# A change to a kernel

A Trainium2 kernel in raw Bass. Each change is traced through the code before it is run; then its result is given, and at the end why.

## The inputs

From the reference program:

~~~python
kernel_name = 'mk_metaformer_d1_conv_nhwc128_r2_3d5edc'
_drawn_inputs = setup_inputs
def setup_inputs(seed: int=0):
    np.random.seed(seed)
    _w = jnp.asarray
    def _rec_inputs():
        import jax
        import jax.numpy as jnp
        _gk = jax.random.key(seed)
        x = -0.0003972 + 0.9999 * jax.random.normal(jax.random.fold_in(_gk, 1), (1, 160, 160, 64), jnp.float32)
        return x
    x = _rec_inputs()
    def _L0_conv_setup():
        import jax, jax.numpy as jnp
        import numpy as np
        B, N, D, H, DH = (1, 160, 64, 4, 32)
        INNER = H * DH
        key = jax.random.key(seed)
        ks = jax.random.split(key, 7)
        sd = D ** (-0.5)
        return {'pairwise_repr': jax.random.normal(ks[0], (B, N, N, D), dtype=jnp.float32), 'mask': jnp.ones((B, N), dtype=bool), 'Wq': jax.random.normal(ks[1], (D, INNER), dtype=jnp.float32) * sd, 'Wk': jax.random.normal(ks[2], (D, INNER), dtype=jnp.float32) * sd, 'Wv': jax.random.normal(ks[3], (D, INNER), dtype=jnp.float32) * sd, 'Wg': jax.random.normal(ks[4], (D, INNER), dtype=jnp.float32) * sd, 'Wo': jax.random.normal(ks[5], (INNER, D), dtype=jnp.float32) * INNER ** (-0.5), 'Wb': jax.random.normal(ks[6], (D, H), dtype=jnp.float32) * sd}
    _L0_conv_all = _L0_conv_setup()
    _L0_conv_in = {k: v for k, v in _L0_conv_all.items() if k in ('mask', 'Wq', 'Wk', 'Wv', 'Wg', 'Wo', 'Wb')}
    del _L0_conv_all
    def _L0_ffn_setup():
        import jax, jax.numpy as jnp
        import numpy as np
        B, N, D, C, E, K = (8, 4096, 64, 64, 8, 2)
        key = jax.random.key(seed)
        k0, k1, k2 = jax.random.split(key, 3)
        x = jax.random.normal(k0, (B, N, D), dtype=jnp.float32)
        router_w = jax.random.normal(k1, (D, E), dtype=jnp.float32) * 0.05
        router_b = jnp.zeros((E,), dtype=jnp.float32)
        expert_w = jax.random.normal(k2, (E, D, C), dtype=jnp.float32) * (1.0 / np.sqrt(D))
        expert_b = jnp.zeros((E, C), dtype=jnp.float32)
        return {'x': x, 'router_w': router_w, 'router_b': router_b, 'expert_w': expert_w, 'expert_b': expert_b}
    _L0_ffn_all = _L0_ffn_setup()
    _L0_ffn_in = {k: v for k, v in _L0_ffn_all.items() if k in ('router_w', 'router_b', 'expert_w', 'expert_b')}
    del _L0_ffn_all
    return {'x': x, 'L0_conv_mask': _L0_conv_in['mask'], 'L0_conv_Wq': _L0_conv_in['Wq'], 'L0_conv_Wk': _L0_conv_in['Wk'], 'L0_conv_Wv': _L0_conv_in['Wv'], 'L0_conv_Wg': _L0_conv_in['Wg'], 'L0_conv_Wo': _L0_conv_in['Wo'], 'L0_conv_Wb': _L0_conv_in['Wb'], 'L0_ffn_router_w': _L0_ffn_in['router_w'], 'L0_ffn_router_b': _L0_ffn_in['router_b'], 'L0_ffn_expert_w': _L0_ffn_in['expert_w'], 'L0_ffn_expert_b': _L0_ffn_in['expert_b']}
def setup_inputs(seed=0):
    import zlib
    import numpy as np
    out = dict(_drawn_inputs(seed))
    spreads = {'L0_ffn_router_b': (0.0, 0.1), 'L0_ffn_expert_b': (0.0, 0.1)}
    factors = {}
    for name, (base, spread) in spreads.items():
        noise = np.random.default_rng([zlib.crc32(name.encode()), seed]).standard_normal(out[name].shape)
        drawn = base * np.exp(spread * noise) if base else spread * noise
        out[name] = jnp.asarray(drawn.astype(out[name].dtype))
    for name, factor in factors.items():
        out[name] = (out[name] * factor).astype(out[name].dtype)
    return out
~~~

## The kernel

This version passes the check below. Parts that the changes do not touch are left out, as marked.

~~~python
from contextlib import ExitStack
import concourse.bass as bass
from concourse import mybir
ALU = mybir.AluOpType
ACT = mybir.ActivationFunctionType
AX = mybir.AxisListType
F32 = mybir.dt.float32
F16 = mybir.dt.float16
P = 128
N = 160
D = 64
H = 4
DH = 32
E = 8
RG = 4
TG = RG * N
T = TG // P
GROUPS = N // RG
REST = N - P
CH = TG // 2
NT = H + 1
UP = 16.0
SCALE = DH ** -0.5
EPS1, EPS2 = 1e-6, 1e-5
FAR = 1e30
ROOT_D = float(D) ** 0.5
def need(eng, sem, value):
    if isinstance(value, int) and value <= 0:
        return
    eng.wait_ge(sem, value)
def build(nc, x, WqT, WkT, Wv, Wg, Wo, Wb, router_w, router_b, expert_w, expert_b, mask, out):
    with ExitStack() as ctx:
        def sb(name, shape, dt=F32):
            return ctx.enter_context(nc.sbuf_tensor(name, shape, dt))
        def sem(name):
            return ctx.enter_context(nc.semaphore(name))
        ps_scores = [[ctx.enter_context(nc.psum_tensor(f"ps_scores{a}{b}", [P, 512], F32))
                      for b in range(2)] for a in range(2)]
        ps_y = ctx.enter_context(nc.psum_tensor("ps_y", [P, 512], F32))
        ps_pt = ctx.enter_context(nc.psum_tensor("ps_pt", [P, 512], F32))
        ps_o = ctx.enter_context(nc.psum_tensor("ps_o", [P, 512], F32))
        ps_m = ctx.enter_context(nc.psum_tensor("ps_m", [P, 512], F32))
        ps_m16 = ps_m[:].bitcast(F16)
# ... lines 44 to 47 left out
        eps1, eps2 = sb("eps1", [P, T]), sb("eps2", [P, T])
        order = sb("order", [P, T, E])
# ... lines 50 to 57 left out
        rb = sb("rb", [P, T, E])
# ... lines 59 to 78 left out
        xs_mask = [sb(f"xs_mask{a}", [P, TG], F16) for a in range(2)]
        b_stage = [sb(f"b_stage{a}", [P, N]) for a in range(2)]
        xs = [sb(f"xs{a}", [P, TG], F16) for a in range(2)]
        y_hi = [sb(f"y_hi{c}", [P, H, CH], F16) for c in range(2)]
        y_lo = [sb(f"y_lo{c}", [P, H, CH], F16) for c in range(2)]
        v_main = [sb(f"v_main{a}", [P, RG, P]) for a in range(2)]
# ... lines 85 to 91 stand in the diff
        pn_main = [sb(f"pn_main{a}", [P, H, P]) for a in range(2)]
        pn_rest = [sb(f"pn_rest{a}", [P, H, REST]) for a in range(2)]
# ... lines 94 to 96 left out
        og = sb("og", [P, TG])
# ... lines 98 to 100 left out
        xs2 = sb("xs2", [P, T, P], F16)
        lg = sb("lg", [P, T, E])
        rt = sb("rt", [P, 8, T, E])
        rs = sb("rs", [P, 12, T])
        coef = sb("coef", [P, T, E])
        c_stack = sb("c_stack", [P, P], F16)
        c_t = sb("c_t", [P, P], F16)
# ... lines 108 to 115 left out
        wprep, gprod_done, w_ready = sem("wprep"), sem("gprod_done"), sem("w_ready")
        x_loaded = [sem(f"x_loaded{a}") for a in range(2)]
        sq_done, sq2_done = sem("sq_done"), sem("sq2_done")
        lnA, lnP, lnS, hi_ready, lo_ready = sem("lnA"), sem("lnP"), sem("lnS"), sem("hi_ready"), sem("lo_ready")
        t1_done, xs_made, b_done, b_evac = sem("t1_done"), sem("xs_made"), sem("b_done"), sem("b_evac")
        xs_kept = [sem(f"xs_kept{a}") for a in range(2)]
        b_written = [sem(f"b_written{a}") for a in range(2)]
# ... lines 123 to 129 stand in the diff
        g_done, g_evac = sem("g_done"), sem("g_evac")
        av_done, og_done, ogh_done, ogl_done = sem("av_done"), sem("og_done"), sem("ogh_done"), sem("ogl_done")
        wo_done, x1_done = sem("wo_done"), sem("x1_done")
        ln2A, ln2P, ln2S, hi2_ready, lo2_ready = sem("ln2A"), sem("ln2P"), sem("ln2S"), sem("hi2_ready"), sem("lo2_ready")
        t2_done, xs2_done = sem("t2_done"), sem("xs2_done")
        rt_done, lg_done, rt_step, rt_exp = sem("rt_done"), sem("lg_done"), sem("rt_step"), sem("rt_exp")
        c_ready, ct_done, ct_evac = sem("c_ready"), sem("ct_done"), sem("ct_evac")
        e_done, prod_done, mix_step, cb_done, yall_done, res_done = (
            sem("e_done"), sem("prod_done"), sem("mix_step"), sem("cb_done"), sem("yall_done"), sem("res_done"))
        res_stored = [sem(f"res_stored{a}") for a in range(2)]
        x_flat = x.rearrange("a r j d -> (a r j d)")
        out_flat = out.rearrange("a r j d -> (a r j d)")
        b_flat = b_dram.rearrange("r h j -> (r h j)")
        tokens = lambda flat, start: flat[bass.ds(start, TG * D)].rearrange("(p t d) -> p t d", p=P, t=T)
# ... lines 144 to 151 stand in the diff
            step(1, 1, 1, 1, 0)
            pairs_loop(eng, lambda n, a: step(n, a, 1, 1, 1), 2, GROUPS)
# ... lines 154 to 166 stand in the diff
            ld = lambda dst, src: sp.dma_start(dst, src).then_inc(w_loaded, 16)
            for half_ in range(2):
# ... lines 169 to 171 left out
                ld(w_raw[rows, X0:X0 + 512].rearrange("p (e c) -> p e c", e=E), expert_w.rearrange("e d c -> d e c"))
# ... lines 173 to 244 left out
        def _(pool):
# ... lines 246 to 262 left out
            def ln_scale(g, a, sums, step, eps, own):
# ... lines 264 to 274 left out
            def norm_main(g, r):
                a = r % 2
                pool.wait_ge(rinv_done, 4 * g + r + 1)
                need(pool, beta_done, 4 * g + r - 1)
                pool.tensor_tensor(pn_main[a][:], probs[a][:, 0:H, 0:P],
                                   rinv[a][:, 0:H].unsqueeze(2).broadcast_to([P, H, P]), ALU.mult).then_inc(pnm_done, 1)
            def og_low(g, r):
                pool.wait_ge(ogh_done, 4 * g + r + 1)
                pool.tensor_tensor(og_lo[:, N * r:N * r + N], og[:, N * r:N * r + N], og_hi[:, N * r:N * r + N],
                                   ALU.subtract).then_inc(ogl_done, 1)
            def mix(g, t):
                a, b = t % 2, 15 * g + 3 * t
                pool.wait_ge(prod_done, 5 * g + t + 1)
                pool.tensor_tensor(add1[a][:], prod[a][:, 0:4, :], prod[a][:, 4:8, :], ALU.add).then_inc(mix_step, 1)
                pool.wait_ge(mix_step, b + 1)
                pool.tensor_tensor(add2[a][:], add1[a][:, 0:2, :], add1[a][:, 2:4, :], ALU.add).then_inc(mix_step, 1)
                pool.wait_ge(mix_step, b + 2)
                if t == 0:
# ... lines 293 to 313 stand in the diff
            def square(g, a, src_done, sums, own):
                act.wait_ge(src_done, 3 * g + 3)
                need(act, sums, g - 1)
                act.activation(sq[a][:], xc[a][:], ACT.Square).then_inc(own, 1)
            def high(g, a, scaled, transposed, before, own):
                act.wait_ge(scaled, 3 * g + 3)
                need(act, transposed, before)
                act.activation(hl[a][:, :, 0, :], xn[a][:], ACT.Copy, scale=ROOT_D).then_inc(own, 1)
            def make_xs(g, a):
# ... lines 323 to 325 left out
                act.activation(xs[a][:].rearrange("c (p t) -> c t p", t=T),
                               ps_m16[:, 0:TG].rearrange("c (t p) -> c t p", t=T), ACT.Copy).then_inc(xs_made, 1)
            def phase1(n, a, g0, g1, g2):
                if g0: square(n, a, lnA, lnS, sq_done)
                if g2: make_xs(n - 2, a)
                if g1: high(n - 1, 1 - a, lnP, t1_done, n - 2, hi_ready)
# ... lines 332 to 343 stand in the diff
                act.wait_ge(alpha_done, q + 1)
                need(act, av_done, q - 1)
                act.activation(pt_main[a][:, :, 0:P], ps_pt[:].rearrange("j (h i) -> j h i", h=H),
                               ACT.Copy).then_inc(ptm_done, 1)
            def pt_beta(n, r):
                q, a = 4 * n + r, r % 2
                act.wait_ge(beta_done, q + 1)
                act.activation(pt_main[a][:, :, P:N], ps_o[:, N:N + P].rearrange("j (h i) -> j h i", h=H),
                               ACT.Copy).then_inc(ptb_done, 1)
                act.activation(pt_pack[a][:, 0:P], ps_o[:, N + P:N + 2 * P], ACT.Copy).then_inc(ptb_done, 1)
# ... lines 354 to 360 stand in the diff
                act.activation(og_hi[:, N * r:N * r + N], og[:, N * r:N * r + N], ACT.Copy).then_inc(ogh_done, 1)
            def keep_v(n, a):
                act.wait_ge(v_done, n + 1)
                need(act, av_done, 4 * (n - 1))
                act.activation(v_main[a][:], ps_m[:].rearrange("j (r e) -> j r e", r=RG), ACT.Copy,
                               scale=1.0 / UP).then_inc(v_evac, 1)
            def tanh_gate(n, a, c):
                act.wait_ge(g_done, 2 * n + c + 1)
# ... lines 369 to 421 stand in the diff
        @KE.vector
        def _(dve):
            made = [0]
            def prep(ins):
                ins.then_inc(wprep, 1)
# ... lines 427 to 466 left out
            def sum_squares(g, a, squared, scaled, own):
                dve.wait_ge(squared, g + 1)
                need(dve, scaled, 3 * (g - 1))
                dve.tensor_reduce(ln_s[a][:, 2, :], sq[a][:], AX.X, ALU.add).then_inc(own, 1)
            def low(g, a, high_done, own):
                dve.wait_ge(high_done, g + 1)
                dve.scalar_tensor_tensor(out=hl[a][:, :, 1, :], in0=xn[a][:], scalar=ROOT_D, in1=hl[a][:, :, 0, :],
                                         op0=ALU.mult, op1=ALU.subtract).then_inc(own, 1)
            def phase1(n, a, g0, g1, g2):
                if g2: low(n - 2, a, hi_ready, lo_ready)
                if g1: sum_squares(n - 1, 1 - a, sq_done, lnP, lnS)
                if g0:
                    dve.wait_ge(x_loaded[a], 8 * n + 16 - 8 * a)
                    center(n, a, xin, lnA, sq_done, lnP)
# ... lines 481 to 487 stand in the diff
            dve.tensor_tensor(bias_lo[:], bias32[:], bias_hi[:], ALU.subtract).then_inc(b_ready, 1)
            def row_max(n, r, u):
                a, k0, k1 = r % 2, (0, 3)[u], (3, NT)[u]
                i = 8 * n + 2 * r + u
                dve.wait_ge(s_done, i + 1)
# ... lines 493 to 500 stand in the diff
                need(dve, pnm_done, q - 1)
# ... lines 502 to 517 stand in the diff
                dve.wait_ge(g_evac, 2 * n + 2)
                need(dve, ogl_done, q - 3)
                dve.scalar_tensor_tensor(out=og[:, N * r:N * r + N], in0=gate[a][:, N * r:N * r + N], scalar=1.0,
                                         in1=ps_o[:, 0:N], op0=ALU.add, op1=ALU.mult).then_inc(og_done, 1)
            def keep_v_rest(n, a):
                dve.wait_ge(vr_done, n + 1)
                need(dve, av_done, 4 * (n - 1))
                dve.tensor_tensor(v_bd[a][:],
                                  ps_m[:, 0:RG * DH].rearrange("j (r e) -> j r e", r=RG).unsqueeze(2).broadcast_to([P, RG, H, DH]),
                                  headmask[:].unsqueeze(1).unsqueeze(3).broadcast_to([P, RG, H, DH]),
                                  ALU.mult).then_inc(vr_evac, 1)
            def attention_out(g, a):
                dve.wait_ge(wo_done, g + 1)
                dve.wait_ge(x_loaded[a], 8 * GROUPS + 8 * g + 16 - 8 * a)
                need(dve, res_done, g - 1)
                dve.scalar_tensor_tensor(out=x1[a][:], in0=ps_m[:, 0:T * D].rearrange("p (t d) -> p t d", t=T),
                                         scalar=0.5 / UP, in1=xin[a][:], op0=ALU.mult, op1=ALU.add).then_inc(x1_done, 1)
# ... lines 535 to 577 stand in the diff
                                  coef[:, t, :].unsqueeze(2).broadcast_to([P, E, D]), ALU.mult).then_inc(prod_done, 1)
            def finish(g, a):
                dve.wait_ge(cb_done, g + 1)
                dve.wait_ge(mix_step, 15 * g + 15)
                dve.tensor_tensor(yall[:], ps_m[:, 0:T * D].rearrange("p (t d) -> p t d", t=T), ymix[:], ALU.add).then_inc(yall_done, 1)
                dve.wait_ge(yall_done, g + 1)
                need(dve, res_stored[a], 8 * g - 8 * a)
# ... lines 585 to 629 stand in the diff
        @KE.tensor
        def _(pe):
# ... lines 632 to 658 left out
            def y_of(g, c, h, a):
# ... lines 660 to 666 left out
            def scores(n, r, u, a):
# ... lines 668 to 670 left out
                full, part = xs[a][:, N * r:N * r + N], xs_mask[a][:, N * r:N * r + N]
# ... lines 672 to 686 left out
            def alpha(n, r):
                q, a = 4 * n + r, r % 2
                pe.wait_ge(pnm_done, q + 1)
                need(pe, ptm_done, q)
                for h in range(H):
                    last = pe.transpose(ps_pt[:, P * h:P * h + P], pn_main[a][:, h, :], ident[:])
                last.then_inc(alpha_done, 1)
            def beta(n, r):
                q, a = 4 * n + r, r % 2
                pe.wait_ge(pnr_done, 2 * q + 2)
# ... lines 697 to 707 stand in the diff
                pe.wait_ge(v_evac, n + 1)
                pe.wait_ge(vr_evac, n + 1)
                need(pe, og_done, q)
                for h in range(H):
# ... lines 712 to 728 stand in the diff
                        o = ps_m[32 * h:32 * h + 32, DH * r:DH * r + DH]
                        mm(o, lhsT=cols, rhs=w_hi[:, V0 + DH * h:V0 + DH * h + DH], start=True, stop=False)
# ... lines 731 to 760 stand in the diff
                    mm(o, lhsT=og_hi[:, t:TG:T], rhs=w_hi[:, O0:O0 + D], start=True, stop=False)
# ... lines 762 to 833 stand in the diff
            run_steps(pe, step)
# ... lines 835 to 854 left out
~~~

## The check

Each version is built for the chip and then run in the instruction-level simulator with its race detector on. The run must end, and the outputs must be finite and agree with the reference within bounds. A version can fail by a data race, a semaphore race, a deadlock, NaN or inf, wrong values, a read of memory that it has not written, or a refusal by the build. The simulator fills memory that was never written with NaN and refuses most reads of bytes that still belong to an earlier tile.

## Change 1, to the kernel above

~~~diff
--- before.py
+++ after.py
@@ -85,7 +85,6 @@
         v_bd = [sb(f"v_bd{a}", [P, RG, H, DH]) for a in range(2)]
         gate = [sb(f"gate{a}", [P, TG]) for a in range(2)]
         negmax = [sb(f"negmax{a}", [P, NT]) for a in range(2)]
-        nbias = [sb(f"nbias{a}", [P, NT]) for a in range(2)]
         psum_row = [sb(f"psum_row{a}", [P, NT]) for a in range(2)]
         rinv = [sb(f"rinv{a}", [P, NT]) for a in range(2)]
         probs = [sb(f"probs{a}", [P, NT, N]) for a in range(2)]
@@ -123,7 +122,7 @@
         b_loaded, b_ready = sem("b_loaded"), sem("b_ready")
         xs_loaded = [sem(f"xs_loaded{a}") for a in range(2)]
         y_done, yhi_done, ylo_done = sem("y_done"), sem("yhi_done"), sem("ylo_done")
-        s_done, max_done, nb_done, exp_done = sem("s_done"), sem("max_done"), sem("nb_done"), sem("exp_done")
+        s_done, max_done, exp_done = sem("s_done"), sem("max_done"), sem("exp_done")
         rinv_done, pnm_done, pnr_done, tr_done = sem("rinv_done"), sem("pnm_done"), sem("pnr_done"), sem("tr_done")
         alpha_done, beta_done, ptm_done, ptb_done = sem("alpha_done"), sem("beta_done"), sem("ptm_done"), sem("ptb_done")
         v_done, v_evac, vr_done, vr_evac = sem("v_done"), sem("v_evac"), sem("vr_done"), sem("vr_evac")
@@ -144,8 +143,8 @@
         KE = ctx.enter_context(nc.Block())
         def pairs_loop(eng, body, first, end):
             with eng.Fori(0, (end - first) // 2) as i:
-                body(i * 2 + first, 0)
-                body(i * 2 + (first + 1), 1)
+                body(i * 2 + first, first % 2)
+                body(i * 2 + (first + 1), 1 - first % 2)
         N_CONST = 16 + 1 + 2
         def run_phase1(eng, step):
             step(0, 0, 1, 0, 0)
@@ -154,13 +153,16 @@
             step(GROUPS, 0, 0, 1, 1)
             step(GROUPS + 1, 1, 0, 0, 1)
         def run_steps(eng, step):
-            step(0, 0, (1, 0, 0, 1))
-            step(1, 1, (1, 1, 0, 1))
-            pairs_loop(eng, lambda n, a: step(n, a, (1, 1, 1, 1)), 2, GROUPS - 2)
-            step(GROUPS - 2, 0, (1, 1, 1, 1))
-            step(GROUPS - 1, 1, (1, 1, 1, 0))
-            step(GROUPS, 0, (0, 1, 1, 0))
-            step(GROUPS + 1, 1, (0, 0, 1, 0))
+            step(0, 0, (1, 0, 0, 0, 1))
+            step(1, 1, (1, 1, 0, 0, 1))
+            step(2, 0, (1, 1, 1, 0, 1))
+            pairs_loop(eng, lambda n, a: step(n, a, (1, 1, 1, 1, 1)), 3, GROUPS - 1)
+            step(GROUPS - 1, 1, (1, 1, 1, 1, 0))
+            step(GROUPS, 0, (0, 1, 1, 1, 0))
+            step(GROUPS + 1, 1, (0, 0, 1, 1, 0))
+            step(GROUPS + 2, 0, (0, 0, 0, 1, 0))
+        def back(n, r, k, do):
+            return (n, r - k, do[0]) if r >= k else (n - 1, r - k + RG, do[1])
         N_WLOAD = 2 * 5 + 3 + T + 3 * T + 1
         @KE.sync
         def _(sp):
@@ -293,21 +295,17 @@
                     need(pool, yall_done, g)
                 pool.tensor_tensor(ymix[:, t, :], add2[a][:, 0, :], add2[a][:, 1, :], ALU.add).then_inc(mix_step, 1)
             def step(n, a, do):
-                att, wo, ex, _ = do
-                if wo: norm_main(n - 1, 3)
-                if wo: og_low(n - 1, 2)
-                if att: norm_main(n, 0)
-                if wo: og_low(n - 1, 3)
-                if att: norm_main(n, 1)
-                if ex: mix(n - 2, 0)
-                if ex: mix(n - 2, 1)
-                if att: og_low(n, 0)
-                if att: norm_main(n, 2)
-                if ex: mix(n - 2, 2)
-                if ex: mix(n - 2, 3)
-                if ex: mix(n - 2, 4)
-                if wo: ln_scale(n - 1, (a + 1) % 2, ln2S, lo2_ready, eps2, ln2P)
-                if att: og_low(n, 1)
+                att, wo, ex, fin, _ = do
+                for r in range(RG):
+                    if wo: og_low(n - 1, r)
+                    g1, r1, on = back(n, r, 1, do)
+                    if on: norm_main(g1, r1)
+                    if r == 0 and ex: ln_scale(n - 2, a, ln2S, lo2_ready, eps2, ln2P)
+                    if r == 0 and fin: mix(n - 3, 0)
+                    if r == 1 and fin: mix(n - 3, 1)
+                    if r == 1 and fin: mix(n - 3, 2)
+                    if r == 2 and fin: mix(n - 3, 3)
+                    if r == 2 and fin: mix(n - 3, 4)
             run_steps(pool, step)
         @KE.scalar
         def _(act):
@@ -332,12 +330,12 @@
             run_phase1(act, phase1)
             def exp(n, r, u):
                 a, k0, k1 = r % 2, (0, 3)[u], (3, NT)[u]
-                act.wait_ge(nb_done, 8 * n + 2 * r + u + 1)
+                act.wait_ge(max_done, 8 * n + 2 * r + u + 1)
                 need(act, pnm_done, 4 * n + r - 1)
                 need(act, pnr_done, 2 * (4 * n + r - 1))
                 for k in range(k0, k1):
                     e = act.activation(probs[a][:, k, :], ps_scores[a][u][:, (k - k0) * N:(k - k0 + 1) * N], ACT.Exp,
-                                       bias=nbias[a][:, k:k + 1], scale=1.0 / UP, accum_out=psum_row[a][:, k:k + 1])
+                                       bias=negmax[a][:, k:k + 1], accum_out=psum_row[a][:, k:k + 1])
                 e.then_inc(exp_done, 1)
             def pt_alpha(n, r):
                 q, a = 4 * n + r, r % 2
@@ -354,7 +352,7 @@
             def y_high(g, c, h):
                 act.wait_ge(y_done, 8 * g + 4 * c + h + 1)
                 need(act, s_done, 8 * (g - 1) + 4 * (c + 1))
-                act.activation(y_hi[c][:, h, :], ps_y[:, 0:CH], ACT.Copy).then_inc(yhi_done, 1)
+                act.activation(y_hi[c][:, h, :], ps_y[:, 0:CH], ACT.Copy, scale=1.0 / UP).then_inc(yhi_done, 1)
             def og_high(n, r):
                 act.wait_ge(og_done, 4 * n + r + 1)
                 need(act, wo_done, n)
@@ -369,53 +367,43 @@
                 need(act, og_done, 4 * (n - 1))
                 act.activation(gate[a][:, CH * c:CH * c + CH], ps_m[:, 0:CH], ACT.Tanh,
                                scale=0.5 / UP).then_inc(g_evac, 1)
+            def keep_xs2(g):
+                act.wait_ge(t2_done, g + 1)
+                need(act, e_done, 5 * g)
+                act.activation(xs2[:], ps_m16[:, 0:TG].rearrange("c (t p) -> c t p", t=T), ACT.Copy).then_inc(xs2_done, 1)
+            def router_exp(g):
+                act.wait_ge(rt_step, 21 * g + 12)
+                act.activation(rs[:, 5, :], rs[:, 4, :], ACT.Exp, scale=1.0 / UP).then_inc(rt_exp, 1)
+            def keep_coef(g):
+                act.wait_ge(ct_done, g + 1)
+                act.activation(c_t[:], ps_m16[:, 0:P], ACT.Copy).then_inc(ct_evac, 1)
             def step(n, a, do):
-                att, wo, ex, more = do
-                b = 1 - a
-                if att: keep_v(n, a)
-                if att: exp(n, 0, 0)
-                if att: exp(n, 0, 1)
-                if wo: pt_alpha(n - 1, 3)
-                if att: y_high(n, 1, 0)
-                if wo: pt_beta(n - 1, 3)
-                if att: tanh_gate(n, a, 0)
-                if ex: high(n - 2, a, ln2P, t2_done, n - 2, hi2_ready)
-                if wo: og_high(n - 1, 2)
-                if att: y_high(n, 1, 1)
-                if att: tanh_gate(n, a, 1)
-                if ex:
-                    act.wait_ge(t2_done, n - 1)
-                    if not isinstance(n, int) or n > 2:
-                        act.wait_ge(e_done, 5 * (n - 2))
-                    act.activation(xs2[:], ps_m16[:, 0:TG].rearrange("c (t p) -> c t p", t=T), ACT.Copy).then_inc(xs2_done, 1)
-                if att: exp(n, 1, 0)
-                if att: exp(n, 1, 1)
-                if att: pt_alpha(n, 0)
-                if att: y_high(n, 1, 2)
-                if att: pt_beta(n, 0)
-                if wo: og_high(n - 1, 3)
-                if att: y_high(n, 1, 3)
-                if att: exp(n, 2, 0)
-                if att: exp(n, 2, 1)
-                if att: pt_alpha(n, 1)
-                if more: y_high(n + 1, 0, 0)
-                if att: pt_beta(n, 1)
-                if ex:
-                    act.wait_ge(rt_step, 21 * (n - 2) + 12)
-                    act.activation(rs[:, 5, :], rs[:, 4, :], ACT.Exp, scale=1.0 / UP).then_inc(rt_exp, 1)
-                if att: og_high(n, 0)
-                if more: y_high(n + 1, 0, 1)
-                if ex:
-                    act.wait_ge(ct_done, n - 1)
-                    act.activation(c_t[:], ps_m16[:, 0:P], ACT.Copy).then_inc(ct_evac, 1)
-                if att: exp(n, 3, 0)
-                if wo: square(n - 1, b, ln2A, ln2S, sq2_done)
-                if att: exp(n, 3, 1)
-                if att: pt_alpha(n, 2)
-                if more: y_high(n + 1, 0, 2)
-                if att: pt_beta(n, 2)
-                if att: og_high(n, 1)
-                if more: y_high(n + 1, 0, 3)
+                att, wo, ex, fin, more = do
+                for r in range(RG):
+                    g1, r1, on1 = back(n, r, 1, do)
+                    g2, r2, on2 = back(n, r, 2, do)
+                    g3, r3, on3 = back(n, r, 3, do)
+                    if on1: exp(g1, r1, 1)
+                    if r == 0 and att: keep_v(n, a)
+                    if r == 0 and ex: square(n - 2, a, ln2A, ln2S, sq2_done)
+                    if r == 2 and fin: keep_coef(n - 3)
+                    if r == 0 and att: y_high(n, 1, 0)
+                    if r == 1 and att: y_high(n, 1, 3)
+                    if r == 2 and more: y_high(n + 1, 0, 1)
+                    if att: exp(n, r, 0)
+                    if r == 2 and ex: keep_xs2(n - 2)
+                    if on2: pt_alpha(g2, r2)
+                    if r == 0 and att: y_high(n, 1, 1)
+                    if r == 2 and more: y_high(n + 1, 0, 2)
+                    if on2: pt_beta(g2, r2)
+                    if r == 0 and att: tanh_gate(n, a, 0)
+                    if r == 1 and ex: high(n - 2, a, ln2P, t2_done, n - 2, hi2_ready)
+                    if r == 0 and att: y_high(n, 1, 2)
+                    if r == 1 and more: y_high(n + 1, 0, 0)
+                    if r == 2 and more: y_high(n + 1, 0, 3)
+                    if on3: og_high(g3, r3)
+                    if r == 0 and att: tanh_gate(n, a, 1)
+                    if r == 3 and ex: router_exp(n - 2)
             for h in range(H):
                 y_high(0, 0, h)
             run_steps(act, step)
@@ -481,7 +469,7 @@
                 if g2:
                     dve.wait_ge(b_done, n - 1)
                     need(dve, b_written[a], 8 * (n - 2) - 8 * a)
-                    dve.tensor_copy(b_stage[a][:], ps_y[:, 0:N]).then_inc(b_evac, 1)
+                    dve.tensor_scalar(b_stage[a][:], ps_y[:, 0:N], 1.0 / UP, None, ALU.mult).then_inc(b_evac, 1)
             run_phase1(dve, phase1)
             dve.wait_ge(b_loaded, 16 * 5)
             prep(dve.tensor_copy(bias_hi[:], bias32[:]))
@@ -493,8 +481,6 @@
                 dve.tensor_reduce(negmax[a][:, k0:k1],
                                   ps_scores[a][u][:, 0:(k1 - k0) * N].rearrange("i (k j) -> i k j", j=N),
                                   AX.X, ALU.max, negate=True).then_inc(max_done, 1)
-                dve.wait_ge(max_done, i + 1)
-                dve.tensor_scalar(nbias[a][:, k0:k1], negmax[a][:, k0:k1], 1.0 / UP, None, ALU.mult).then_inc(nb_done, 1)
             def norm_rest(n, r):
                 q, a = 4 * n + r, r % 2
                 dve.wait_ge(exp_done, 2 * q + 2)
@@ -502,16 +488,20 @@
                 dve.reciprocal(rinv[a][:], psum_row[a][:]).then_inc(rinv_done, 1)
                 dve.wait_ge(rinv_done, q + 1)
                 need(dve, beta_done, q - 1)
+                need(dve, tr_done, q - 1)
                 dve.tensor_scalar(pn_pack[a][:], probs[a][:, H, :], rinv[a][:, H:NT], None, ALU.mult).then_inc(pnr_done, 1)
                 dve.tensor_tensor(pn_rest[a][:], probs[a][:, 0:H, P:N],
                                   rinv[a][:, 0:H].unsqueeze(2).broadcast_to([P, H, REST]), ALU.mult).then_inc(pnr_done, 1)
+            def turn_rest(n, r):
+                q, a = 4 * n + r, r % 2
                 dve.wait_ge(pnr_done, 2 * q + 1)
                 need(dve, av_done, q - 1)
                 dve.transpose(pt_pack[a][:, P:N], pn_pack[a][:, P:N]).then_inc(tr_done, 1)
             def y_low(g, c, h):
                 i = 8 * g + 4 * c + h
                 dve.wait_ge(yhi_done, i + 1)
-                dve.tensor_tensor(y_lo[c][0:D, h, :], ps_y[0:D, 0:CH], y_hi[c][0:D, h, :], ALU.subtract).then_inc(ylo_done, 1)
+                dve.scalar_tensor_tensor(out=y_lo[c][0:D, h, :], in0=ps_y[0:D, 0:CH], scalar=1.0 / UP,
+                                         in1=y_hi[c][0:D, h, :], op0=ALU.mult, op1=ALU.subtract).then_inc(ylo_done, 1)
             def gated(n, r, a):
                 q = 4 * n + r
                 dve.wait_ge(av_done, q + 1)
@@ -535,43 +525,48 @@
                 dve.wait_ge(x1_done, g + 1)
                 center(g, a, x1, ln2A, sq2_done, ln2P)
             wide = lambda v: v.unsqueeze(2).broadcast_to([P, T, E])
-            def route(g, part):
-                def then(ins, k):
-                    ins.then_inc(rt_step, 1)
-                    dve.wait_ge(rt_step, 21 * g + k)
+            def route(g, steps):
                 L, tt, red = lg[:], dve.tensor_tensor, dve.tensor_reduce
-                if part == 0:
-                    dve.wait_ge(rt_done, g + 1)
-                    tt(L, ps_m[:, 0:T * E].rearrange("p (t e) -> p t e", t=T), rb[:], ALU.add).then_inc(lg_done, 1)
-                    dve.wait_ge(lg_done, g + 1)
-                    then(red(rs[:, 0, :], L, AX.X, ALU.max), 1)
-                    then(tt(rt[:, 0], L, wide(rs[:, 0, :]), ALU.is_equal), 2)
-                    then(tt(rt[:, 1], rt[:, 0], order[:], ALU.mult), 3)
-                    then(red(rs[:, 1, :], rt[:, 1], AX.X, ALU.max), 4)
-                    then(tt(rt[:, 2], rt[:, 1], wide(rs[:, 1, :]), ALU.is_equal), 5)
-                if part == 1:
-                    then(dve.scalar_tensor_tensor(out=rt[:, 3], in0=rt[:, 2], scalar=-FAR, in1=L, op0=ALU.mult, op1=ALU.add), 6)
-                    then(red(rs[:, 2, :], rt[:, 3], AX.X, ALU.max), 7)
-                    then(tt(rt[:, 4], rt[:, 3], wide(rs[:, 2, :]), ALU.is_equal), 8)
-                    then(tt(rt[:, 5], rt[:, 4], order[:], ALU.mult), 9)
-                    then(red(rs[:, 3, :], rt[:, 5], AX.X, ALU.max), 10)
-                    then(tt(rt[:, 6], rt[:, 5], wide(rs[:, 3, :]), ALU.is_equal), 11)
-                    then(tt(rs[:, 4, :], rs[:, 2, :], rs[:, 0, :], ALU.subtract), 12)
-                if part == 2:
-                    dve.wait_ge(rt_exp, g + 1)
-                    then(dve.tensor_scalar(rs[:, 6, :], rs[:, 5, :], 1.0, None, ALU.add), 13)
-                    then(dve.reciprocal(rs[:, 7, :], rs[:, 6, :]), 14)
-                    then(tt(rs[:, 8, :], rs[:, 5, :], rs[:, 7, :], ALU.mult), 15)
-                    then(tt(rt[:, 7], rt[:, 2], wide(rs[:, 7, :]), ALU.mult), 16)
-                    then(tt(rt[:, 0], rt[:, 6], wide(rs[:, 8, :]), ALU.mult), 17)
-                    then(tt(coef[:], rt[:, 7], rt[:, 0], ALU.add), 18)
-                    flat = coef[:].rearrange("p t e -> p (t e)")
-                    then(dve.tensor_copy(c_stack[:, 0:40], flat), 19)
-                    then(tt(c_stack[:, 40:80], flat, c_stack[:, 0:40], ALU.subtract), 20)
-                    then(dve.tensor_copy(c_stack[:, 80:120], c_stack[:, 0:40]), 21)
+                flat = coef[:].rearrange("p t e -> p (t e)")
+                for k in steps:
+                    if k == 0:
+                        dve.wait_ge(rt_done, g + 1)
+                        tt(L, ps_m[:, 0:T * E].rearrange("p (t e) -> p t e", t=T), rb[:], ALU.add).then_inc(lg_done, 1)
+                        continue
+                    if k == 1:
+                        dve.wait_ge(lg_done, g + 1)
+                    else:
+                        dve.wait_ge(rt_step, 21 * g + k - 1)
+                    if k == 13:
+                        dve.wait_ge(rt_exp, g + 1)
+                    if k == 1: i = red(rs[:, 0, :], L, AX.X, ALU.max)
+                    if k == 2: i = tt(rt[:, 0], L, wide(rs[:, 0, :]), ALU.is_equal)
+                    if k == 3: i = tt(rt[:, 1], rt[:, 0], order[:], ALU.mult)
+                    if k == 4: i = red(rs[:, 1, :], rt[:, 1], AX.X, ALU.max)
+                    if k == 5: i = tt(rt[:, 2], rt[:, 1], wide(rs[:, 1, :]), ALU.is_equal)
+                    if k == 6: i = dve.scalar_tensor_tensor(out=rt[:, 3], in0=rt[:, 2], scalar=-FAR, in1=L,
+                                                            op0=ALU.mult, op1=ALU.add)
+                    if k == 7: i = red(rs[:, 2, :], rt[:, 3], AX.X, ALU.max)
+                    if k == 8: i = tt(rt[:, 4], rt[:, 3], wide(rs[:, 2, :]), ALU.is_equal)
+                    if k == 9: i = tt(rt[:, 5], rt[:, 4], order[:], ALU.mult)
+                    if k == 10: i = red(rs[:, 3, :], rt[:, 5], AX.X, ALU.max)
+                    if k == 11: i = tt(rt[:, 6], rt[:, 5], wide(rs[:, 3, :]), ALU.is_equal)
+                    if k == 12: i = tt(rs[:, 4, :], rs[:, 2, :], rs[:, 0, :], ALU.subtract)
+                    if k == 13: i = dve.tensor_scalar(rs[:, 6, :], rs[:, 5, :], 1.0, None, ALU.add)
+                    if k == 14: i = dve.reciprocal(rs[:, 7, :], rs[:, 6, :])
+                    if k == 15: i = tt(rs[:, 8, :], rs[:, 5, :], rs[:, 7, :], ALU.mult)
+                    if k == 16: i = tt(rt[:, 7], rt[:, 2], wide(rs[:, 7, :]), ALU.mult)
+                    if k == 17: i = tt(rt[:, 0], rt[:, 6], wide(rs[:, 8, :]), ALU.mult)
+                    if k == 18: i = tt(coef[:], rt[:, 7], rt[:, 0], ALU.add)
+                    if k == 19: i = dve.tensor_copy(c_stack[:, 0:40], flat)
+                    if k == 20: i = tt(c_stack[:, 40:80], flat, c_stack[:, 0:40], ALU.subtract)
+                    if k == 21: i = dve.tensor_copy(c_stack[:, 80:120], c_stack[:, 0:40])
+                    i.then_inc(rt_step, 1)
             def weigh(g, t):
                 a = t % 2
                 dve.wait_ge(e_done, 5 * g + t + 1)
+                if t == 0:
+                    dve.wait_ge(rt_step, 21 * g + 18)
                 if t >= 2:
                     dve.wait_ge(mix_step, 15 * g + 3 * (t - 2) + 1)
                 dve.tensor_tensor(prod[a][:], ps_m[:].rearrange("p (e c) -> p e c", e=E),
@@ -585,45 +580,41 @@
                 dve.scalar_tensor_tensor(out=res[a][:], in0=yall[:], scalar=1.0 / UP, in1=x1[a][:],
                                          op0=ALU.mult, op1=ALU.add).then_inc(res_done, 1)
             def step(n, a, do):
-                att, wo, ex, more = do
+                att, wo, ex, fin, more = do
                 b = 1 - a
-                if att: row_max(n, 0, 0)
-                if att: row_max(n, 0, 1)
-                if att: keep_v_rest(n, a)
-                if att: y_low(n, 1, 0)
-                if ex: low(n - 2, a, hi2_ready, lo2_ready)
-                if wo: gated(n - 1, 2, b)
-                if att: y_low(n, 1, 1)
-                if att: norm_rest(n, 0)
-                if att: row_max(n, 1, 0)
-                if att: row_max(n, 1, 1)
-                if att: y_low(n, 1, 2)
-                if ex: route(n - 2, 0)
-                if wo: gated(n - 1, 3, b)
-                if att: y_low(n, 1, 3)
-                if att: norm_rest(n, 1)
-                if att: row_max(n, 2, 0)
-                if ex: route(n - 2, 1)
-                if att: row_max(n, 2, 1)
-                if wo: attention_out(n - 1, b)
-                if more: y_low(n + 1, 0, 0)
-                if ex: route(n - 2, 2)
-                if ex: weigh(n - 2, 0)
-                if att: gated(n, 0, a)
-                if more: y_low(n + 1, 0, 1)
-                if ex: weigh(n - 2, 1)
-                if att: norm_rest(n, 2)
-                if att: row_max(n, 3, 0)
-                if att: row_max(n, 3, 1)
-                if ex: weigh(n - 2, 2)
-                if wo: sum_squares(n - 1, b, sq2_done, ln2P, ln2S)
-                if more: y_low(n + 1, 0, 2)
-                if ex: weigh(n - 2, 3)
-                if att: gated(n, 1, a)
-                if more: y_low(n + 1, 0, 3)
-                if ex: weigh(n - 2, 4)
-                if att: norm_rest(n, 3)
-                if ex: finish(n - 2, a)
+                for r in range(RG):
+                    g1, r1, on1 = back(n, r, 1, do)
+                    g2, r2, on2 = back(n, r, 2, do)
+                    g3, r3, on3 = back(n, r, 3, do)
+                    if att: row_max(n, r, 0)
+                    if r == 1 and fin: weigh(n - 3, 1)
+                    if r == 3 and ex: route(n - 2, range(1, 4))
+                    if on1: norm_rest(g1, r1)
+                    if r == 0 and ex: sum_squares(n - 2, a, sq2_done, ln2P, ln2S)
+                    if on2: turn_rest(g2, r2)
+                    if r == 0 and att: y_low(n, 1, 0)
+                    if r == 1 and att: y_low(n, 1, 3)
+                    if r == 2 and more: y_low(n + 1, 0, 1)
+                    if r == 3 and ex: route(n - 2, range(4, 7))
+                    if att: row_max(n, r, 1)
+                    if r == 0 and att: keep_v_rest(n, a)
+                    if r == 1 and fin: weigh(n - 3, 2)
+                    if r == 3 and ex: route(n - 2, range(7, 9))
+                    if r == 3 and wo: attention_out(n - 1, b)
+                    if r == 3 and ex: route(n - 2, range(9, 13))
+                    if r == 0 and att: y_low(n, 1, 1)
+                    if r == 2 and more: y_low(n + 1, 0, 2)
+                    if r == 1 and fin: weigh(n - 3, 3)
+                    if r == 1 and ex: low(n - 2, a, hi2_ready, lo2_ready)
+                    if r == 2 and fin: finish(n - 3, b)
+                    if on3: gated(g3, r3, a if r == 3 else b)
+                    if r == 0 and att: y_low(n, 1, 2)
+                    if r == 1 and more: y_low(n + 1, 0, 0)
+                    if r == 2 and more: y_low(n + 1, 0, 3)
+                    if r == 1 and fin: weigh(n - 3, 4)
+                    if r == 2 and ex: route(n - 2, range(0, 1))
+                    if r == 3 and ex: route(n - 2, range(13, 22))
+                    if r == 3 and ex: weigh(n - 2, 0)
             for h in range(H):
                 y_low(0, 0, h)
             run_steps(dve, step)
@@ -697,11 +688,11 @@
                 need(pe, og_done, q - 1)
                 pe.transpose(ps_o[:, N:N + P], pn_pack[a][:, 0:P], ident[:])
                 pe.transpose(ps_o[:, N + P:N + 2 * P], pn_rest[a][:].rearrange("i h j -> i (h j)"), ident[:]).then_inc(beta_done, 1)
-            def attend(n, r, a):
+            def attend(n, r, a, more_beta):
                 q, b = 4 * n + r, r % 2
                 pe.wait_ge(ptm_done, q + 1)
                 pe.wait_ge(tr_done, q + 1)
-                if more_beta[0]:
+                if more_beta:
                     pe.wait_ge(ptb_done, 2 * q + 4)
                 else:
                     pe.wait_ge(ptb_done, 2 * q + 2)
@@ -712,17 +703,20 @@
                     mm(ps_o[32 * h:32 * h + 32, 0:N], lhsT=v_main[a][:, r, 32 * h:32 * h + 32], rhs=pt_main[b][:, h, :],
                        start=True, stop=False)
                 mm(ps_o[:, 0:N], lhsT=v_bd[a][:, r].rearrange("j h e -> j (h e)"), rhs=pt_pack[b][:], start=False, stop=True).then_inc(av_done, 1)
-            more_beta = [True]
+            reader = [None, 0]
+            def take_m(sem_, value):
+                if reader[0] is not None:
+                    need(pe, *reader)
+                reader[:] = sem_, value
             def project_v(n, a):
-                need(pe, x1_done, n - 1)
-                need(pe, yall_done, n - 2)
+                take_m(v_evac, n + 1)
                 for r in range(RG):
                     cols = xs[a][:, N * r:N * r + P]
                     mm(ps_m[:, P * r:P * r + P], lhsT=cols, rhs=w_hi[:, V0:V0 + P], start=True, stop=False)
                     last = mm(ps_m[:, P * r:P * r + P], lhsT=cols, rhs=w_lo[:, V0:V0 + P], start=False, stop=True)
                 last.then_inc(v_done, 1)
             def project_v_rest(n, a):
-                pe.wait_ge(v_evac, n + 1)
+                take_m(vr_evac, n + 1)
                 for r in range(RG):
                     cols = xs[a][:, N * r + P:N * r + N]
                     for h in range(H):
@@ -731,30 +725,22 @@
                         last = mm(o, lhsT=cols, rhs=w_lo[:, V0 + DH * h:V0 + DH * h + DH], start=False, stop=True)
                 last.then_inc(vr_done, 1)
             def project_gate(n, a, c):
-                if c == 0:
-                    pe.wait_ge(vr_evac, n + 1)
-                else:
-                    pe.wait_ge(g_evac, 2 * n + 1)
+                take_m(g_evac, 2 * n + c + 1)
                 cols = xs[a][:, CH * c:CH * c + CH]
                 mm(ps_m[:, 0:CH], lhsT=w_hi[:, G0:G0 + P], rhs=cols, start=True, stop=False)
                 mm(ps_m[:, 0:CH], lhsT=w_lo[:, G0:G0 + P], rhs=cols, start=False, stop=True).then_inc(g_done, 1)
-            def turn2(g, a, att):
-                if att:
-                    pe.wait_ge(g_evac, 2 * (g + 2) + 2)
-                need(pe, yall_done, g)
-                need(pe, x1_done, g + 1)
+            def turn2(g, a):
+                take_m(xs2_done, g + 1)
                 turn(g, a, lo2_ready, t2_done)
             def router(g):
+                take_m(lg_done, g + 1)
                 pe.wait_ge(xs2_done, g + 1)
                 for t in range(T):
                     mm(ps_m[:, E * t:E * t + E], lhsT=xs2[:, t, :], rhs=w_hi[:, R0:R0 + E], start=True, stop=False)
                     last = mm(ps_m[:, E * t:E * t + E], lhsT=xs2[:, t, :], rhs=w_lo[:, R0:R0 + E], start=False, stop=True)
                 last.then_inc(rt_done, 1)
-            def project_out(g, att, ex):
-                if att:
-                    pe.wait_ge(g_evac, 2 * (g + 1) + 2)
-                if ex:
-                    pe.wait_ge(lg_done, g)
+            def project_out(g):
+                take_m(x1_done, g + 1)
                 pe.wait_ge(ogl_done, 4 * g + 4)
                 for t in range(T):
                     o = ps_m[:, D * t:D * t + D]
@@ -762,72 +748,56 @@
                     mm(o, lhsT=og_hi[:, t:TG:T], rhs=w_lo[:, O0:O0 + D], start=False, stop=False)
                     last = mm(o, lhsT=og_lo[:, t:TG:T], rhs=w_hi[:, O0:O0 + D], start=False, stop=True)
                 last.then_inc(wo_done, 1)
-            def experts(g, t, wo):
-                if t == 0:
-                    pe.wait_ge(lg_done, g + 1)
-                    if wo: pe.wait_ge(x1_done, g + 2)
-                elif t == 2:
-                    pe.wait_ge(ct_evac, g + 1)
-                else:
-                    pe.wait_ge(prod_done, 5 * g + t)
+            def experts(g, t):
+                take_m(prod_done, 5 * g + t + 1)
                 mm(ps_m[:], lhsT=xs2[:, t, :], rhs=w_hi[:, X0:X0 + 512], start=True, stop=False)
                 mm(ps_m[:], lhsT=xs2[:, t, :], rhs=w_lo[:, X0:X0 + 512], start=False, stop=True).then_inc(e_done, 1)
             def turn_coef(g):
-                pe.wait_ge(prod_done, 5 * g + 2)
+                take_m(ct_evac, g + 1)
                 pe.wait_ge(rt_step, 21 * g + 21)
                 pe.transpose(ps_m16[:, 0:P], c_stack[:], ident16[:]).then_inc(ct_done, 1)
             def expert_bias(g):
-                pe.wait_ge(prod_done, 5 * g + 5)
+                take_m(yall_done, g + 1)
+                pe.wait_ge(ct_evac, g + 1)
                 for t in range(T):
                     last = mm(ps_m[:, D * t:D * t + D], lhsT=c_t[:], rhs=eb_sel[:, t, :], start=True, stop=True)
                 last.then_inc(cb_done, 1)
             def step(n, a, do):
-                att, wo, ex, more = do
+                att, wo, ex, fin, more = do
                 b = 1 - a
-                if att: scores(n, 0, 0, a)
-                if att: project_v(n, a)
-                if att: scores(n, 0, 1, a)
-                if att: project_v_rest(n, a)
-                if wo: alpha(n - 1, 3)
-                if att: y_of(n, 1, 0, a)
-                if wo: beta(n - 1, 3)
-                if att: project_gate(n, a, 0)
-                if wo: attend(n - 1, 2, b)
-                if att: y_of(n, 1, 1, a)
-                if att: project_gate(n, a, 1)
-                if att: scores(n, 1, 0, a)
-                if ex: turn2(n - 2, a, att)
-                if att: scores(n, 1, 1, a)
-                if att: alpha(n, 0)
-                if att: y_of(n, 1, 2, a)
-                if att: beta(n, 0)
-                if ex: router(n - 2)
-                more_beta[0] = bool(att)
-                if wo: attend(n - 1, 3, b)
-                more_beta[0] = True
-                if att: y_of(n, 1, 3, a)
-                if att: scores(n, 2, 0, a)
-                if att: scores(n, 2, 1, a)
-                if wo: project_out(n - 1, att, ex)
-                if att: alpha(n, 1)
-                if more: y_of(n + 1, 0, 0, b)
-                if att: beta(n, 1)
-                if ex: experts(n - 2, 0, wo)
-                if att: attend(n, 0, a)
-                if more: y_of(n + 1, 0, 1, b)
-                if ex: experts(n - 2, 1, wo)
-                if att: scores(n, 3, 0, a)
-                if ex: turn_coef(n - 2)
-                if att: scores(n, 3, 1, a)
-                if ex: experts(n - 2, 2, wo)
-                if att: alpha(n, 2)
-                if more: y_of(n + 1, 0, 2, b)
-                if att: beta(n, 2)
-                if ex: experts(n - 2, 3, wo)
-                if att: attend(n, 1, a)
-                if more: y_of(n + 1, 0, 3, b)
-                if ex: experts(n - 2, 4, wo)
-                if ex: expert_bias(n - 2)
+                if not isinstance(n, int) or n >= 3: reader[:] = prod_done, 5 * (n - 3) + 1
+                elif n == 2: reader[:] = x1_done, n - 1
+                elif n == 1: reader[:] = g_evac, 2 * n
+                for r in range(RG):
+                    g2, r2, on2 = back(n, r, 2, do)
+                    g3, r3, on3 = back(n, r, 3, do)
+                    if att: scores(n, r, 0, a)
+                    if r == 0 and att: project_v(n, a)
+                    if r == 1 and fin: experts(n - 3, 1)
+                    if r == 2 and fin: turn_coef(n - 3)
+                    if r == 0 and att: y_of(n, 1, 0, a)
+                    if r == 1 and att: y_of(n, 1, 3, a)
+                    if r == 2 and more: y_of(n + 1, 0, 1, b)
+                    if att: scores(n, r, 1, a)
+                    if r == 0 and att: project_v_rest(n, a)
+                    if r == 1 and fin: experts(n - 3, 2)
+                    if r == 2 and ex: turn2(n - 2, a)
+                    if r == 3 and wo: project_out(n - 1)
+                    if on2: alpha(g2, r2)
+                    if r == 0 and att: y_of(n, 1, 1, a)
+                    if r == 2 and more: y_of(n + 1, 0, 2, b)
+                    if on2: beta(g2, r2)
+                    if r == 0 and att: project_gate(n, a, 0)
+                    if r == 1 and fin: experts(n - 3, 3)
+                    if r == 2 and fin: expert_bias(n - 3)
+                    if on3: attend(g3, r3, a if r == 3 else b, on2)
+                    if r == 0 and att: y_of(n, 1, 2, a)
+                    if r == 1 and more: y_of(n + 1, 0, 0, b)
+                    if r == 2 and more: y_of(n + 1, 0, 3, b)
+                    if r == 0 and att: project_gate(n, a, 1)
+                    if r == 1 and fin: experts(n - 3, 4)
+                    if r == 2 and ex: router(n - 2)
+                    if r == 3 and ex: experts(n - 2, 0)
             for h in range(H):
                 y_of(0, 0, h, 0)
             pe.wait_ge(b_ready, 1)
~~~

### Trace

1. The diff, in order:
 - `nbias` and `nb_done` go.
 - `pairs_loop` takes its parity from `first`.
 - `run_steps` gains a `fin` flag and step GROUPS+2; `back` is new.
 - Pool `step`: `norm_main`, `og_low`, `ln_scale`, `mix` move.
 - ACT: `exp` uses `negmax` unscaled, `y_high` scales by 1/UP, `keep_xs2`, `router_exp` and `keep_coef` are split out, the step is reordered.
 - DVE: `b_stage` scaled, `nbias` write removed, `turn_rest` split off `norm_rest`, `y_low` scaled, `route` takes step lists, `weigh(g,0)` waits, reorder.
 - PE: `attend` takes `more_beta`, `take_m` guards bank ps_m, reorder.

2. Loop bounds. `pairs_loop(..., 3, GROUPS - 1)` makes (39-3)//2 = 18 trips: n=3,a=1; n=4,a=0; up to 37 and 38. Then come 39/1, 40/0, 41/1, 42/0. For `first` 2 the parity is still 0 then 1. Parity holds everywhere.

3. Scaling. `exp` loses `scale=1.0 / UP`. Scores are built from y and the bias. `y_high` writes ps_y/16, `y_low` writes ps_y/16 - y_hi, and `b_stage` is multiplied by 1/16 before it goes to DRAM. Both terms shrink alike, and `negate=True` gives -max as the bias. The fp16 low part gets smaller, but its absolute step stays tiny. The operands are legal: each DVE form has one PSUM input.

4. Is `negmax[a]` overwritten while ACT still reads it? `row_max` for q waits `s_done` i+1. Scores q refill ps_scores[a][u], the bank `exp(q-2,u)` reads in the instructions that also read negmax. The printed part of `scores` omits its wait, so this rests on that PSUM reuse being guarded. The removed `nbias` was overwritten by DVE under the same conditions, so the exposure has not grown.

5. Attention pipeline, slot s = 4n+r. PE issues scores(s), alpha and beta(s-2), attend(s-3). DVE does norm_rest(s-1), turn_rest(s-2), gated(s-3). `norm_rest(s-1)` waits `tr_done` s-2, met by turn_rest(s-3) in slot s-1, and `beta_done` s-2, met by beta(s-3) in slot s-1. `turn_rest(s-2)` waits `av_done` s-3, met by attend(s-4) in slot s-1. No cycle here.

6. ps_o is shared by beta output and attention output. Could ACT read it while PE or DVE uses it? attend(q), q=s-3, waits `ptb_done` 2q+4, so pt_beta(q+1) is finished. gated(q) follows `av_done`. The next beta(q+2) waits `og_done` q+1, which is gated(q). At step 40, r=2, `on2` is 0 and attend(39,3) waits 2q+2, the last count that will arrive. At step 0 the first attend is r=3 with `on2` set for (0,1). The Trainium skill makes a same-bank overlap of two engines an error even for two reads; these waits exclude it.

7. ps_m, a middle step n=10. The entry reader is `prod_done` 36, for experts(7,0) issued last in step 9. Then project_v; v_rest waits v_evac 11; gate0 waits vr_evac 11; gate1 waits g_evac 21; experts(7,1) waits g_evac 22; experts 2, 3, 4 wait prod_done 37, 38, 39; turn_coef waits 40; turn2 waits ct_evac 8; expert_bias waits xs2_done 9; router waits yall_done 8; project_out waits lg_done 9; experts(8,0) waits x1_done 10. Every user is preceded by its predecessor's reader. Entries: n=0 has none; n=1 uses g_evac 2; n=2 uses x1_done 1; n=3 uses prod_done 1, and step 2 does issue experts(0,0). n=42 uses 5*39+1, and step 41 has ex=1.

8. Does the group-late tail overwrite data in use? xs2: `keep_xs2(n-2)` waits `e_done` 5*(n-2), so experts(n-3,4) is finished. c_stack: steps 19 to 21 run at r=3, after `finish(n-3)` waited `cb_done`, which follows ct_evac and ct_done. coef: step 18 at r=3 follows finish(n-3), whose wait for mix_step 15g+15 covers weigh(n-3,4), since mix(n-3,4) waited prod_done 5g+5. prod[0]: weigh(n-2,0) follows finish(n-3), which waits mix_step 15g+15. x1[b]: attention_out(n-1) at r=3 waits `res_done` n-2, which is finish(n-3) at r=2.

9. `route` waits. Step k waits `rt_step` 21*g+k-1 before issuing, k=1 waits `lg_done`, k=13 adds `rt_exp`. weigh(g,0) waits 21*g+18, so coef has completed; the Trainium skill warns that a Vector read after a Vector write needs such a wait. ACT's exp waits 21g+12.

10. Could r=3 deadlock? router_exp stands after og_high(n,0), which needs gated(n,0). DVE issues gated before route 13, and attention_out before that needs project_out, which waits ogl_done 4n from Pool's og_low(n-1,3). That needs og_high(n-1,3), in ACT's r=2, after gated(n-1,3) in DVE's r=2. The chain runs forward.

11. Could r=0 to r=2 deadlock? weigh(n-3,2) needs mix(n-3,0), in Pool r=0 after ln_scale(n-2), which needs sum_squares at DVE r=0, ACT's square at r=0 and attention_out(n-2) from the step before. weigh 4 needs mix 2, Pool r=1, which needs weigh 2. finish needs mix 4, Pool r=2, after og_low(n-1,2), from ACT r=1. y_of, y_high and y_low keep one order: (1,0),(1,1),(1,2),(1,3), then (n+1,0,0..3). y_high(n+1,0,0) needs s_done 8n+4, from scores(n,1,1) already issued.

12. og and og_hi. gated(n,0) needs ogl_done 4n-3, which is og_low(n-1,0) in Pool r=0. og_high(n,0) needs wo_done n, from project_out at r=3 issued before attend(n,0). gate[a] and v_main[a] are released by slot 4n-2.

13. The sync queue's loop is not printed. finish(g) now falls in step g+3 instead of at the end of step g+2, and y_of(n+1,0,0) needs its xs load at r=1. Whether a store of res stands ahead of that load in the queue is decided by lines left out.

14. Weighing. No printed line yields a race, a NaN or a cycle, and the scaling balances. The riskiest new access is ps_m under `take_m`, closed by the entry line `reader[:] = prod_done, 5 * (n - 3) + 1`. The remaining doubt is a hang through the unseen sync loop. The forecast is a pass.

Verdict before the run: it passes the check (chance of passing: 72 in 100).

### Result

The version failed with a data race.

~~~text
PsumBankConflict: PSUM bank conflict (core 0): PE WRITE(ps_o) and the earlier Activation READ(ps_o) both use PSUM bank 6, partitions 0-31, and nothing orders them: the earlier instruction is Activation instruction #150 and engine PE is only synchronized with Activation instructions through #148.
Prior Instruction I-943 : ACT Activation out=[dt.float32@pt_pack0_set:[[160, 128], [1, 128]]] in=[dt.float32@ps_o_set+288:[[512, 128], [1, 128]], 0, 1, 0] func=ActivationFunctionType.Copy  update:S[ptb_done]++1
Current Instruction I-3618 :  PE Matmult wait:S[pnr_done]>=4 out=[dt.float32@ps_o_set+160:[[512, 128], [1, 128]]] in=[dt.float32@ident_set:[[128, 128], [1, 128]], dt.float32@pn_pack1_set:[[160, 128], [1, 128]]] start_tensor_calc=True stop_tensor_calc=True is_transpose=True tile_size=(128, 128) tile_position=(0, 0) 
~~~

## Trying a fix

The PE write to `ps_o` at offset 160 reads `pn_pack1` and waits `pnr_done` >= 4: the first transpose of `beta` at q=1. The ACT read, #150, fills `pt_pack0` from offset 288: the second copy of `pt_beta` at q=0. `beta` waits only `pnr_done` and `og_done` q-1, skipped here. For q >= 2, `attend(q-2)` has already waited `ptb_done` 2q, but no attend precedes `beta` 1. The reorder moved `y_of(1,0,3)` behind ACT work that ends before `pt_beta(0)`; `alpha(1)` needs only `ptm_done` 1. The old ACT order put `y_high(n,1,3)` after `pt_beta(n,0)`, likely an accidental guard. A repair must order both q-1 copies before `beta(q)`: `ptb_done` 2q, placed at the write itself. Step 6 missed this start. `alpha` already has its `ptm_done` guard.

~~~diff
--- before.py
+++ after.py
@@ -687,4 +687,5 @@
                 pe.wait_ge(pnr_done, 2 * q + 2)
                 need(pe, og_done, q - 1)
+                need(pe, ptb_done, 2 * q)
                 pe.transpose(ps_o[:, N:N + P], pn_pack[a][:, 0:P], ident[:])
                 pe.transpose(ps_o[:, N + P:N + 2 * P], pn_rest[a][:].rearrange("i h j -> i (h j)"), ident[:]).then_inc(beta_done, 1)
~~~

At q=1 the wait asks for two `ptb_done` increments, exactly the two copies of `pt_beta(0)`. ACT issues them in slot 2 and they need only `beta(0)` and earlier work, so no cycle arises; q=0 skips the wait, and later q already met that count in `attend`. The remaining risk is a fault hidden behind this early stop, above all the unprinted sync loop with `finish` now in step g+3. A pass is more likely than not. Chance of passing: 77 in 100.

The patched version passed the check.

The run confirms that the added `ptb_done` wait cures the fault; nothing was run on a chip. From q=2 on, `attend(q-2)` already demanded that count, so the wait gives up an overlap at q=1 and no part of the change. "`alpha(1)` needs only `ptm_done` 1" is false: it also waits `pnm_done` 2, which implies no ACT work past exp(0,1). That the `ps_y` hand-off was the old guard is inferred, since the waits of `y_of` are left out.

## Why change 1 failed

The Trainium skill's PSUM page gives the rule: two engines may not use one PSUM bank and quadrant at the same time, even at different columns. Such an overlap is a hardware error with damaged data, so a run on a chip would go wrong too when the two overlap in time. Before the change the cover likely came from the ps_y hand-off: PE ran `y_of(n + 1, 0, 0)` before `beta(n, 1)`.

The trace in hindsight. Step 6 failed. It said "The next beta(q+2) waits `og_done` q+1" and "these waits exclude it". That covers a beta when an attend ran in the slot before it. For beta(1) the count is `og_done` 0, which `need` skips.

The step even noted that the first attend is at r=3 of step 0, but did not place it against the beta of the same slot. The PE step prints `if on2: beta(g2, r2)` before `if on3: attend(...)`. Running slots 2 and 3 by hand gives beta(0), beta(1), attend(0), with no `ptb_done` wait between the two betas. The patched version puts one there.

Step 5 listed the same slots and checked for cycles. A check of the removed orderings was missing: the moved y calls that had stood between pt_beta and the next beta were not compared. Step 14's "No printed line yields a race" was therefore false, since the printed `beta`, `attend` and step order show this one. It ranked ps_m as the riskiest access, while the fault was in ps_o. Its doubt about the unseen sync loop did not come true: the patched version passed with that loop untouched.

To carry over. When a pipeline is reordered, list for each PSUM bank the wait that frees it before each write, and run the first two writes by hand: a wait held in a later stage does not protect writes issued before that stage first runs.
